# A change to a kernel

A Trainium2 kernel in Tile for eight cores. Each change is traced through the code before it is run; then its result is given, and at the end why.

## The inputs

From the reference program:

~~~python
kernel_name = 'mk_seq_postln_d2_jaxref_r8_812db2'
~~~

The reference program's inputs, by name, type and shape, before any split over the cores:

~~~text
L0_attn_x: bfloat16 [4, 512, 512]
L0_attn_wq: bfloat16 [512, 4096]
L0_attn_wk: bfloat16 [512, 1024]
L0_attn_wv: bfloat16 [512, 1024]
L0_attn_wo: bfloat16 [4096, 512]
L0_ffn_w12: bfloat16 [1024, 512]
L0_ffn_b12: bfloat16 [1024]
L0_ffn_w3: bfloat16 [512, 512]
L0_ffn_b3: bfloat16 [512]
L1_attn_w_attn: bfloat16 [512, 1536]
L1_attn_b_attn: bfloat16 [1536]
L1_attn_w_proj: bfloat16 [512, 512]
L1_attn_b_proj: bfloat16 [512]
L1_ffn_w12: bfloat16 [1024, 512]
L1_ffn_b12: bfloat16 [1024]
L1_ffn_w3: bfloat16 [512, 512]
L1_ffn_b3: bfloat16 [512]
~~~

## The kernel

This version passes the check below.

~~~python
import math
import ml_dtypes
import numpy as np
import concourse.bass as bass
import concourse.tile as tile
from concourse import mybir
from concourse.libnrt import (
    TRN2_NUM_CORES_PER_NODE,
    PhysicalAddress,
    get_dma_mask_from_physical,
    logical_to_physical_core_id,
)
BF = mybir.dt.bfloat16
F32 = mybir.dt.float32
ACTF = mybir.ActivationFunctionType
OP = mybir.AluOpType
PE, ACT, DVE, POOL, SP = (
    mybir.EngineType.PE,
    mybir.EngineType.Activation,
    mybir.EngineType.DVE,
    mybir.EngineType.Pool,
    mybir.EngineType.SP,
)
EPS = 1e-5
C8 = ("core_a", "core_b", "hbm")
def input_shard_spec():
    spec = {"L0_attn_x": (("core_a", "core_b"), None, None), "L0_attn_wo": ("hbm", None)}
    for n in "qkv":
        spec[f"L0_attn_w{n}"] = (None, "hbm")
    for l in range(2):
        spec[f"L{l}_ffn_w12"] = (C8, None)
        spec[f"L{l}_ffn_w3"] = (C8, None)
    return spec
def _consts():
    half = 64
    inv = 10000.0 ** (-np.arange(half, dtype=np.float64) / half)
    pos = np.arange(512, dtype=np.float64)
    ang = pos[None, :] * inv[:, None]
    cos = np.tile(np.cos(ang), (2, 1))
    sin = np.tile(np.sin(ang), (2, 1))
    i = np.arange(128)
    low = (i[:, None] <= i[None, :]).astype(np.float64)
    upp = (i[:, None] > i[None, :]).astype(np.float64)
    slopes = (2.0 ** (-0.25)) ** np.arange(1, 33, dtype=np.float64)
    def wtab(delta):
        return np.exp(slopes[None, :] * (i[:, None] + delta - 64.0))
    bf, fp = [], []
    off = {}
    for par in range(2):
        sg = np.concatenate([sin[:64], -sin[64:]], 0)
        parts = [
            ("ident", np.eye(128)), ("cos", cos), ("sin", sg),
            ("low", low), ("upp", upp),
            ("w0", wtab(0)), ("w3", wtab(-384 if par == 0 else -128)),
            ("w4", wtab(-256)), ("w5", wtab(-128)),
        ]
        o = 0
        for n, a in parts:
            off[n] = (o, a.shape[1])
            o += a.shape[1]
        bf.append(np.concatenate([a for _, a in parts], 1))
        vm = np.zeros((128, 4))
        for v in range(4):
            vm[:, v] = ((i % 64) // 16 == v) / 16.0
        fparts = [("vm", vm), ("sa", np.full((128, 1), 1.0 - par)), ("sb", np.full((128, 1), float(par))),
                  ("mhalf", np.full((128, 1), -0.5))]
        o = 0
        for n, a in fparts:
            off[n] = (o, a.shape[1])
            o += a.shape[1]
        fp.append(np.concatenate([a for _, a in fparts], 1))
    return (np.stack(bf).astype(np.float32).astype(ml_dtypes.bfloat16),
            np.stack(fp).astype(np.float32), off)
def kernel(tc: tile.TileContext, ins: dict, outs: list) -> None:
    nc = tc.nc
    out = outs[0]
    cbf, cfp, off = _consts()
    cbf_d = nc.inline_tensor(cbf, name="cbf")
    cfp_d = nc.inline_tensor(cfp, name="cfp")
    NB, NF = cbf.shape[2], cfp.shape[2]
    pid = nc.partition_id()
    par = pid % 2
    from contextlib import ExitStack
    with ExitStack() as ctx:
        sb = ctx.enter_context(tc.tile_pool(name="sb", bufs=1))
        wk2 = ctx.enter_context(tc.tile_pool(name="wk2", bufs=2))
        ps_cm = tc.tile_pool(name="ps", bufs=2, space=bass.MemoryType.PSUM)
        ps = ps_cm.__enter__()
        l0w = ctx.enter_context(tc.tile_pool(name="l0w", bufs=1))
        l0_cm = tc.tile_pool(name="l0", bufs=2)
        l0 = l0_cm.__enter__()
        l0a_cm = tc.tile_pool(name="l0a", bufs=1)
        l0a = l0a_cm.__enter__()
        x = ins["L0_attn_x"]
        xs = sb.tile([128, 4, 512], BF, name="xs")
        cb = sb.tile([128, NB], BF, name="cb")
        cf = sb.tile([128, NF], F32, name="cf")
        def cst(n):
            o, w = off[n]
            return (cf if n in ("vm", "sa", "sb", "mhalf") else cb)[:, o:o + w]
        c1 = off["cos"][0]
        c2 = off["low"][0]
        wk = l0a.tile([128, 4, 512], BF, name="wk")
        wv = l0a.tile([128, 4, 512], BF, name="wv")
        wq = [l0a.tile([128, 4, 512], BF, name=f"wq{g}") for g in range(4)]
        wo = l0w.tile([128, 16, 512], BF, name="wo")
        nc.scalar.dma_start(out=cb[:, 0:c1], in_=cbf_d[0, :, 0:c1])
        for j in range(2):
            (nc.sync, nc.scalar)[j].dma_start(out=xs[:, 2 * j:2 * j + 2, :],
                                              in_=x[0, j * 256:(j + 1) * 256, :].rearrange("(a i) c -> i a c", a=2))
        nc.sync.dma_start(out=wk[:], in_=ins["L0_attn_wk"].rearrange("(k i) c -> i k c", i=128))
        nc.scalar.dma_start(out=cb[:, c1:c2], in_=cbf_d[0, :, c1:c2])
        nc.sync.dma_start(out=wq[0][:], in_=ins["L0_attn_wq"][:, 0:512].rearrange("(k i) c -> i k c", i=128))
        nc.sync.dma_start(out=wv[:], in_=ins["L0_attn_wv"].rearrange("(k i) c -> i k c", i=128))
        for g in range(1, 4):
            nc.sync.dma_start(out=wq[g][:], in_=ins["L0_attn_wq"][:, g * 512:(g + 1) * 512].rearrange("(k i) c -> i k c", i=128))
        nc.scalar.dma_start(out=cb[:, c2:NB], in_=cbf_d[bass.ds(par, 1), :, c2:NB].rearrange("a p n -> (a p) n"))
        nc.scalar.dma_start(out=cf[:], in_=cfp_d[bass.ds(par, 1), :, :].rearrange("a p n -> (a p) n"))
        xo = sb.tile([128, 2, 512], BF, name="xo")
        for i in range(2):
            nc.scalar.dma_start(out=xo[:, i, :], in_=x[0, bass.ds((384 - par * 128) if i else par * 128, 128), :])
        ident = cst("ident")
        wn = l0a.tile([128, 2, 2, 512], BF, name="wn")
        for l in range(2):
            nc.sync.dma_start(out=wn[:, l, 0, :], in_=ins[f"L{l}_ffn_w12"][:, :])
            nc.sync.dma_start(out=wn[0:64, l, 1, :], in_=ins[f"L{l}_ffn_w3"][:, :])
        nc.sync.dma_start(out=wo[:], in_=ins["L0_attn_wo"].rearrange("(h d) c -> d h c", d=128))
        brow = sb.tile([128, 4, 1024], BF, name="brow")
        nc.gpsimd.memset(brow[:], 0.0)
        onesrow = sb.tile([128, 128], BF, name="onesrow")
        nc.gpsimd.memset(onesrow[:], 1.0)
        wap = sb.tile([128, 4, 2048], BF, name="wap")
        bqk = sb.tile([128, 4], BF, name="bqk")
        bqkf = sb.tile([128, 4], F32, name="bqkf")
        for l in range(2):
            nc.sync.dma_start(out=brow[0:1, l, :], in_=ins[f"L{l}_ffn_b12"][None, :])
            nc.sync.dma_start(out=brow[0:1, 2, l * 512:(l + 1) * 512], in_=ins[f"L{l}_ffn_b3"][None, :])
        nc.sync.dma_start(out=wap[:, :, 0:1536], in_=ins["L1_attn_w_attn"].rearrange("(k i) c -> i k c", i=128))
        with nc.allow_non_contiguous_dma(reason="bias columns"):
            nc.sync.dma_start(out=bqk[:], in_=ins["L1_attn_b_attn"][0:512].rearrange("(t i) -> i t", i=128))
        nc.sync.dma_start(out=brow[0:1, 3, 0:512], in_=ins["L1_attn_b_attn"][1024:1536][None, :])
        nc.sync.dma_start(out=brow[0:1, 3, 512:1024], in_=ins["L1_attn_b_proj"][None, :])
        nc.sync.dma_start(out=wap[:, :, 1536:2048], in_=ins["L1_attn_w_proj"].rearrange("(k i) c -> i k c", i=128))
        nc.gpsimd.tensor_copy(bqkf[:], bqk[:])
        x1 = sb.tile([128, 2, 512], BF, name="x1")
        x2 = sb.tile([128, 2, 512], BF, name="x2")
        x3 = sb.tile([128, 2, 512], BF, name="x3")
        x4 = sb.tile([128, 2, 512], BF, name="x4")
        wsh = sb.tile([128, 2, 768], BF, name="wsh")
        wall = sb.tile([128, 8, 1536], BF, name="wall")
        def mm(o, a, b, start, stop, **kw):
            return nc.tensor.matmul(o, a, b, start=start, stop=stop, **kw)
        def ln_stats(psum):
            st = wk2.tile([128, 6], F32, name="lnst")
            mv = wk2.tile([128, 2], F32, name="lnmv")
            rs = wk2.tile([128, 1], F32, name="lnrs")
            nc.vector.bn_stats(st[:], psum)
            nc.vector.bn_aggr(mv[:], st[:])
            nc.gpsimd.tensor_scalar(rs[:], mv[:, 1:2], EPS, None, op0=OP.add)
            nc.gpsimd.tensor_tensor(rs[:], rs[:], cst("mhalf"), op=OP.pow)
            return psum, mv, rs
        def ln_apply(h, dst):
            psum, mv, rs = h
            nc.vector.tensor_scalar(dst, psum, mv[:, 0:1], rs[:], op0=OP.subtract, op1=OP.mult)
        NODE = TRN2_NUM_CORES_PER_NODE
        def phys(node4):
            return [logical_to_physical_core_id(lg, node4, trn_type="TRN2") for lg in range(NODE)]
        same = phys(0) == phys(1)
        def arms(engines):
            for arm in tc.SwitchCoreId(engines, n=NODE if same else 4 * NODE):
                table = phys(arm.node_id_4 & 1)
                me = arm.pa.phys
                lg = table.index(me)
                yield lg % 8, me, table[lg - lg % 8:lg - lg % 8 + 8]
        def pair_exchange(pieces, outs_):
            with tc.collective(replica_groups=[list(range(8))], shared_outs=outs_, sems=1, alternate_barrier_sems=True) as cc:
                for r, me, chip in arms([POOL]):
                    to = chip[r ^ 1]
                    mask = get_dma_mask_from_physical(me, to)
                    assert bin(mask).count("1") == 16, hex(mask)
                    pa = PhysicalAddress.from_phys(to)
                    cc.remote_dma_fused([bass.RemoteDMATransfer(dma_engine_mask=mask, pieces=[
                        ([a], [bass.Dst(d, rid=pa.rid, pnc=pa.pnc, write_sem=cc.sems[0].sem)]) for a, d in pieces(r)])])
                cc.wait_inc(cc.sems[0], 16, acquire=outs_)
        part = sb.tile([128, 4, 512], BF, name="part")
        rx = sb.tile([128, 2, 512], BF, name="rx")
        xT = l0a.tile([128, 4, 512], BF, name="xT")
        for j in range(4):
            tp = ps.tile([128, 4, 128], BF, name="pj")
            for k in range(4):
                nc.tensor.transpose(tp[:, k, :], xs[:, j, k * 128:(k + 1) * 128], ident)
            (nc.vector.tensor_copy if j % 2 == 0 else nc.scalar.copy)(xT[:, :, j * 128:(j + 1) * 128], tp[:])
        v1 = l0w.tile([128, 4, 4, 129], BF, name="v1")
        nc.gpsimd.memset(v1[:, :, :, 128], 1.0)
        at = l0w.tile([128, 4, 4, 4, 128], BF, name="at")
        kr = l0w.tile([128, 4, 512], BF, name="kr")
        qr = [l0w.tile([128, 4, 512], BF, name=f"qr{g}") for g in range(4)]
        def rope(ps_, dst, pool):
            c, s = cst("cos"), cst("sin")
            qb_ = l0.tile([128, 512], BF, name="rq")
            u = l0.tile([128, 512], BF, name="ru")
            w = l0.tile([128, 512], BF, name="rw_")
            nc.scalar.copy(qb_[:], ps_)
            nc.vector.tensor_tensor(u[:], qb_[:], c, op=OP.mult)
            nc.vector.tensor_tensor(w[64:128], qb_[0:64], s[0:64], op=OP.mult)
            nc.vector.tensor_tensor(w[0:64], qb_[64:128], s[64:128], op=OP.mult)
            (nc.gpsimd if pool else nc.vector).tensor_tensor(dst, u[:], w[:], op=OP.add)
        def proj_k(g):
            pk = ps.tile([128, 512], F32, name="pj")
            for k in range(4):
                mm(pk[:], wk[:, k, g * 128:(g + 1) * 128], xT[:, k, :], k == 0, k == 3)
            rope(pk[:], kr[:, g, :], g > 0)
        def proj_q(g, hi):
            pq = ps.tile([128, 512], F32, name="pj")
            for k in range(4):
                mm(pq[:], wq[g][:, k, hi * 128:(hi + 1) * 128], xT[:, k, :], k == 0, k == 3)
            rope(pq[:], qr[g][:, hi, :], g > 0 and hi == 2)
        def proj_v(j):
            pvv = ps.tile([128, 512], F32, name="pj")
            for k in range(4):
                mm(pvv[:], xT[:, k, j * 128:(j + 1) * 128], wv[:, k, :], k == 0, k == 3)
            nc.scalar.copy(v1[:, j, :, 0:128], pvv[:].rearrange("i (v d) -> i v d", v=4))
        def share(l):
            tp = ps.tile([128, 768], BF, name="pj")
            for k in range(4):
                nc.tensor.transpose(tp[:, k * 128:(k + 1) * 128], wn[:, l, 0, k * 128:(k + 1) * 128], ident)
            for k in range(4):
                nc.tensor.transpose(tp[:, 512 + k * 64:512 + (k + 1) * 64], wn[0:64, l, 1, k * 128:(k + 1) * 128], ident[0:64, 0:64])
            nc.vector.tensor_copy(wsh[:, l, :], tp[:])
        def gather_ffn():
            with tc.collective(replica_groups=[list(range(8))], shared_outs=[wall[:]], sems=1, alternate_barrier_sems=True) as cc:
                inc = cc.remote_dma_broadcast_einops(wall[:], wsh[:].rearrange("p l c -> p (l c)"),
                                                     remote_sem=cc.sems[0], repeat="R p f -> S p R f")
                cc.wait_inc(cc.sems[0], inc, acquire=[wall[:]])
        ptd, and_ = {}, {}
        def scores(g, b):
            for i, j in enumerate([b] if b == 0 else [b, b - 1]):
                s = ps.tile([128, 4, 128], F32, name="s")
                mm(s[:], kr[:, g, j * 128:(j + 1) * 128], qr[g][:, :, b * 128:(b + 1) * 128], True, True)
                pt = l0.tile([128, 4, 128], BF, name=f"pt{i}", bufs=3)
                nc.scalar.activation(pt[:], s[:], ACTF.Exp, scale=128.0 ** -0.5)
                nc.gpsimd.affine_select(pt[:], pt[:], pattern=[[0, 4], [-1 if i else 1, 128]],
                                        compare_op=OP.is_gt if i else OP.is_ge, fill=0.0, base=0,
                                        channel_multiplier=1 if i else -1)
                ptd[g, b, j] = pt
        def pv(g, b):
            keys = [b] if b == 0 else [b, b - 1]
            an = and_[g, b] = l0.tile([128, 4, 128], BF, name="an")
            for gp in range(2):
                po = ps.tile([128, 2, 129], F32, name="po", bufs=3)
                for gi in range(2):
                    for i, j in enumerate(keys):
                        mm(po[:, gi, :], ptd[g, b, j][:, gp * 2 + gi, :], v1[:, j, g, :], i == 0, i == len(keys) - 1)
                rc = l0.tile([128, 2], F32, name="rc")
                nc.vector.reciprocal(rc[:], po[:, :, 128])
                nc.vector.tensor_tensor(an[:, gp * 2:gp * 2 + 2, :], po[:, :, 0:128], rc[:, :, None].to_broadcast((128, 2, 128)), op=OP.mult)
        def att(g, b):
            tr = ps.tile([128, 4, 128], BF, name="tr", bufs=1)
            for c in range(4):
                nc.tensor.transpose(tr[:, c, :], and_[g, b][:, c, :], ident)
            nc.scalar.copy(at[:, b, g, :, :], tr[:])
        ORDER = (1, 0, 2, 3)
        acc = {}
        def wo_mm(b, lo, hi):
            if lo == 0:
                acc[b] = ps.tile([128, 512], F32, name="pj")
            for h in range(lo, hi):
                mm(acc[b][:], at[:, b, h // 4, h % 4, :], wo[:, h, :], h == 0, h == 15)
            if hi == 16:
                nc.scalar.copy(part[:, b, :], acc[b][:])
        def wo_exchange(i):
            blks = ORDER[2 * i:2 * i + 2]
            pair_exchange(lambda r: [(part[:, blks[r % 2], :], rx[:, i, :])], [rx[:, i, :]])
        steps = [(g, b) for g in range(4) for b in ORDER]
        fill = {}
        for g in range(3):
            n = 4 * g
            fill[n] = [lambda g=g: proj_q(g + 1, 1)]
            fill[n + 1] = [lambda g=g: proj_q(g + 1, 2), lambda g=g: proj_q(g + 1, 3)]
            fill[n + 2] = [lambda g=g: proj_k(g + 2)] if g < 2 else []
            fill[n + 3] = [lambda g=g: proj_q(g + 2, 0)] if g < 2 else []
        fill[6] += [lambda: share(0)]
        fill[7] += [lambda: share(1), gather_ffn]
        fill[10] = [lambda: wo_mm(1, 0, 4)]
        fill[11] = [lambda: wo_mm(1, 4, 8)]
        fill[12] = [lambda: wo_mm(1, 8, 12)]
        fill[13] = [lambda: wo_mm(0, 0, 6)]
        fill[14] = [lambda: wo_mm(0, 6, 9)]
        fill[15] = [lambda: wo_mm(1, 12, 16), lambda: wo_mm(0, 9, 12)]
        with tc.manual_schedule(engines={PE, ACT, DVE}):
            proj_k(0)
            for hi in range(4):
                proj_q(0, hi)
            for j in range(2):
                proj_v(j)
            scores(*steps[0])
            proj_k(1)
            for j in range(2, 4):
                proj_v(j)
            proj_q(1, 0)
            for n, st in enumerate(steps):
                if n + 1 < 16:
                    scores(*steps[n + 1])
                for f in fill[n]:
                    f()
                pv(*st)
                if n:
                    att(*steps[n - 1])
            att(*steps[15])
            wo_mm(0, 12, 16)
        wo_exchange(0)
        l0a_cm.__exit__(None, None, None)
        l0_cm.__exit__(None, None, None)
        l1 = ctx.enter_context(tc.tile_pool(name="l1", bufs=1, reuse_waits="tile"))
        wk3 = ctx.enter_context(tc.tile_pool(name="wk3", bufs=2, reuse_waits="tile"))
        def trans(src, name, pool, pname, act):
            tp = pool.tile([128, 4, 128], BF, name=pname)
            for k in range(4):
                nc.tensor.transpose(tp[:, k, :], src[:, k * 128:(k + 1) * 128], ident)
            d = wk3.tile([128, 4, 128], BF, name=name)
            if act:
                nc.scalar.copy(d[:], tp[:])
            else:
                nc.vector.tensor_copy(d[:], tp[:])
            return d
        def norm1(i):
            y = ps.tile([128, 512], F32, name="s") if i == 0 else pso.tile([128, 512], F32, name="o")
            own = part[:, bass.ds(par if i == 0 else 3 - par, 1), :]
            mm(y[:], ident, xo[:, i, :], True, False)
            mm(y[:], ident, own.rearrange("p a c -> p (a c)"), False, False)
            mm(y[:], ident, rx[:, i, :], False, True)
            return ln_stats(y[:])
        def ffn_h(l, u, xt, ms=range(4), hu=None):
            if hu is None:
                hu = psh.tile([128, 4, 128], F32, name="h")
            for m in ms:
                for k in range(4):
                    mm(hu[:, m, :], wall[:, u * 4 + m, l * 768 + k * 128:l * 768 + (k + 1) * 128], xt[:, k, :], k == 0, False)
                mm(hu[:, m, :], brow[:, l, (u * 4 + m) * 128:(u * 4 + m + 1) * 128], onesrow[:], False, True)
            return hu
        def flat(ap):
            return ap.rearrange("i t q -> i (t q)")
        def ffn_g(h0):
            th = wk3.tile([128, 512], BF, name="th")
            g = wk3.tile([128, 512], BF, name="g")
            nc.scalar.activation(th[:], flat(h0[:]), ACTF.Tanh, scale=0.5)
            nc.vector.scalar_tensor_tensor(g[:], th[:], 1.0, flat(h0[:]), op0=OP.add, op1=OP.mult)
            return g
        def ffn_x4(g, h1):
            x4T = wk3.tile([128, 4, 128], BF, name="x4T")
            nc.vector.scalar_tensor_tensor(flat(x4T[:]), g[:], 0.5, flat(h1[:]), op0=OP.mult, op1=OP.mult)
            return x4T
        def residual(xin, brow_):
            o = pso.tile([128, 512], F32, name="o")
            mm(o[:], ident, xin, True, False)
            mm(o[:], onesrow[:], brow_, False, False)
            return o
        def ffn_o(l, o, x4T):
            for m in range(4):
                mm(o[:], x4T[:, m, :], wall[:, :, l * 768 + 512 + m * 64:l * 768 + 512 + (m + 1) * 64], False, m == 3)
            return ln_stats(o[:])
        kT = l1.tile([128, 2, 4, 128], BF, name="kT")
        vt = l1.tile([128, 2, 512], BF, name="vt")
        rk = l1.tile([128, 2, 4, 128], BF, name="rk")
        rv = l1.tile([128, 2, 512], BF, name="rv")
        qb = l1.tile([128, 2, 4, 128], BF, name="qb")
        qm = l1.tile([128, 2, 4, 4, 128], BF, name="qm")
        qX = l1.tile([128, 4, 4, 128], BF, name="qX")
        def proj_qk(u, xt):
            pp = psh.tile([128, 4, 128], F32, name="h")
            for t in range(4):
                for k in range(4):
                    mm(pp[:, t, :], wap[:, k, u * 512 + t * 128:u * 512 + (t + 1) * 128], xt[:, k, :], k == 0, k == 3)
            return pp
        def qkv(b, xt, before_q=None):
            pk = proj_qk(1, xt)
            nc.scalar.copy(kT[:, b, :, :], pk[:])
            pv_ = pso.tile([128, 512], F32, name="o")
            mm(pv_[:], onesrow[:], brow[:, 3, 0:512], True, False)
            for k in range(4):
                mm(pv_[:], xt[:, k, :], wap[:, k, 1024:1536], False, k == 3)
            nc.scalar.copy(vt[:, b, :], pv_[:])
            if before_q:
                before_q()
            pq = proj_qk(0, xt)
            nc.vector.tensor_tensor(qb[:, b, :, :], pq[:], bqkf[:][:, :, None].to_broadcast((128, 4, 128)), op=OP.add)
            for v in range(4):
                vm = cst("vm")[:, v:v + 1]
                if v == 3 and b == 0:
                    nc.scalar.activation(qm[:, b, :, v, :], qb[:, b, :, :], ACTF.Copy, scale=vm)
                else:
                    nc.vector.tensor_scalar(qm[:, b, :, v, :], qb[:, b, :, :], vm, None, op0=OP.mult)
        def weighted(i, vsrc, wn_, eng):
            w = l1.tile([128, 32, 18], BF, name=f"vw{i}")
            wc = cst(wn_)
            nc.gpsimd.memset(w[:, :, 17], 1.0)
            nc.gpsimd.tensor_copy(w[:, :, 16], wc)
            eng.tensor_tensor(w[:, :, 0:16], vsrc.rearrange("i (h d) -> i h d", d=16),
                              wc[:, :, None].to_broadcast((128, 32, 16)), op=OP.mult)
            return w
        def l1_scores(t, q, ksrc, mask):
            s = pss.tile([128, 2, 4, 128], F32, name="s")
            for r in range(2):
                mm(s[:, r, :, :], ksrc[r * 64:(r + 1) * 64, t, :], q[r * 64:(r + 1) * 64], True, True)
            pt = wk3.tile([128, 2, 4, 128], BF, name="pt", bufs=3)
            nc.scalar.activation(pt[:], s[:], ACTF.Exp)
            if mask:
                nc.vector.tensor_tensor(pt[:, 0], pt[:, 0], cst("low")[:, None, :].to_broadcast((128, 4, 128)), op=OP.mult)
                nc.gpsimd.affine_select(pt[:, 1], pt[:, 1], pattern=[[0, 4], [1, 128]], compare_op=OP.is_ge, fill=0.0, base=0, channel_multiplier=-1)
            return pt
        def l1_pv(av, t, pt, vw, first, last):
            for hh in range(8):
                mm(av[:, hh, :], pt[:, hh // 4, hh % 4, :], vw[:, t * 8 + hh, :], first and hh == 0, last, skip_group_check=True)
        ao = l1.tile([128, 2, 512], BF, name="ao")
        oF = l1.tile([128, 4, 8, 18], F32, name="oF")
        oX = l1.tile([128, 4, 8, 18], F32, name="oX")
        oC = l1.tile([128, 2, 4, 8, 18], F32, name="oC")
        def finish(b, t, base):
            oc = oC[:, b, t]
            nc.vector.scalar_tensor_tensor(oc.rearrange("i h d -> i (h d)"), oX[:, t].rearrange("i h d -> i (h d)"), cst(("sb", "sa")[b]),
                                           base.rearrange("i h d -> i (h d)"), op0=OP.mult, op1=OP.add)
            rw = wk3.tile([128, 8], F32, name="rw")
            nc.vector.reciprocal(rw[:], oc[:, :, 16])
            nc.vector.tensor_tensor(ao[:, b, t * 128:(t + 1) * 128].rearrange("i (h d) -> i h d", d=16),
                                    oc[:, :, 0:16], rw[:, :, None].to_broadcast((128, 8, 16)), op=OP.mult)
        def proj(o, aT):
            for k in range(4):
                mm(o[:], aT[:, k, :], wap[:, k, 1536:2048], False, k == 3)
            return ln_stats(o[:])
        def warm(dst, n, cols=512):
            for _ in range(n):
                mm(dst[:, 0:cols], ident, cst("cos")[:, 0:cols], True, True)
        with tc.manual_schedule(engines={PE, ACT, DVE}):
            wo_mm(2, 0, 16)
            ln = norm1(0)
            wo_mm(3, 0, 10)
            ln_apply(ln, x1[:, 0, :])
            xtF = trans(x1[:, 0, :], "xt", ps, "s", True)
            wo_mm(3, 10, 16)
        wo_exchange(1)
        ps_cm.__exit__(None, None, None)
        pss = ctx.enter_context(tc.tile_pool(name="pss", bufs=2, space=bass.MemoryType.PSUM, reuse_waits="tile"))
        psh = ctx.enter_context(tc.tile_pool(name="psh", bufs=2, space=bass.MemoryType.PSUM, reuse_waits="tile"))
        pso = ctx.enter_context(tc.tile_pool(name="pso", bufs=2, space=bass.MemoryType.PSUM, reuse_waits="tile"))
        with tc.manual_schedule(engines={PE, ACT, DVE}):
            h0 = ffn_h(0, 0, xtF)
            gF = ffn_g(h0)
            h1 = ffn_h(0, 1, xtF)
            lnL = norm1(1)
            x4F = ffn_x4(gF, h1)
            o = residual(x1[:, 0, :], brow[:, 2, 0:512])
            ln_apply(lnL, x1[:, 1, :])
            lnF = ffn_o(0, o, x4F)
            xtL = trans(x1[:, 1, :], "xt", pso, "o", True)
            h0 = ffn_h(0, 0, xtL)
            ln_apply(lnF, x2[:, 0, :])
            gL = ffn_g(h0)
            h1 = ffn_h(0, 1, xtL)
            xtF = trans(x2[:, 0, :], "xt2", pso, "o", True)
            x4L = ffn_x4(gL, h1)
            o = residual(x1[:, 1, :], brow[:, 2, 0:512])
            lnL = ffn_o(0, o, x4L)
            qkv(0, xtF, lambda: ln_apply(lnL, x2[:, 1, :]))
        pair_exchange(lambda r: [(flat(kT[:, 0, :, :]), flat(rk[:, 0, :, :])), (vt[:, 0, :], rv[:, 0, :])], [rk[:, 0], rv[:, 0]])
        with tc.manual_schedule(engines={PE, ACT, DVE}):
            xtL = trans(x2[:, 1, :], "xt2", pso, "o", True)
            vwF = weighted(0, vt[:, 0, :], "w0", nc.vector)
            pts = [l1_scores(0, qm[:, 0, 0], kT[:, 0], True)]
            qkv(1, xtL)
            for t in range(1, 4):
                pts.append(l1_scores(t, qm[:, 0, t], kT[:, 0], True))
                av = pso.tile([128, 8, 18], F32, name="o")
                l1_pv(av, t - 1, pts[t - 1], vwF, True, True)
                nc.vector.tensor_copy(oF[:, t - 1], av[:])
        pair_exchange(lambda r: [(flat(kT[:, r % 2, :, :]), flat(rk[:, 1, :, :])), (vt[:, r % 2, :], rv[:, 1, :])], [rk[:, 1], rv[:, 1]])
        with tc.manual_schedule(engines={PE, ACT, DVE}):
            vw2 = weighted(2, vt[:, 0, :], "w3", nc.gpsimd)
            vw3 = weighted(3, rv[:, 0, :], "w4", nc.gpsimd)
            vwL = weighted(1, vt[:, 1, :], "w0", nc.gpsimd)
            for t in range(4):
                nc.vector.tensor_copy(qX[:, t], qm[:, bass.ds(1 - par, 1), t].rearrange("i a v q -> i (a v) q"))
            vwX = weighted(4, rv[:, 1, :], "w5", nc.vector)
            jobs = [(0, 3, None)]
            jobs += [("X", t, l) for t, l in zip(range(4), range(4))]
            jobs += [(n, t, None) for t in range(4) for n in (2, 3, 1)]
            st = {}
            def tail(k):
                kind, t, _ = jobs[k]
                if kind == "X":
                    nc.vector.tensor_copy(oX[:, t], st["av"][:])
                    finish(0, t, oF[:, t])
                elif kind == 0:
                    nc.vector.tensor_copy(oF[:, 3], st["av"][:])
                elif kind == 1:
                    finish(1, t, st["av"])
            def c_trans():
                st["aT"] = trans(ao[:, 0, :], "aT", psh, "h", False)
            def c_proj():
                st["o"] = psh.tile([128, 512], F32, name="h")
                mm(st["o"][:], ident, x2[:, 0, :], True, False)
                mm(st["o"][:], onesrow[:], brow[:, 3, 512:1024], False, False)
                st["ln"] = proj(st["o"], st["aT"])
            def c_ln():
                ln_apply(st["ln"], x3[:, 0, :])
            def c_trans2():
                st["xt"] = trans(x3[:, 0, :], "xt", psh, "h", False)
            def c_h(u, ms):
                st["h", u] = ffn_h(1, u, st["xt"], ms, st.get(("h", u)))
            def c_g():
                st["g"] = ffn_g(st["h", 0])
            def c_x4():
                st["x4"] = ffn_x4(st["g"], st["h", 1])
            def c_o():
                st["o"] = psh.tile([128, 512], F32, name="h")
                mm(st["o"][:], ident, x3[:, 0, :], True, False)
                mm(st["o"][:], onesrow[:], brow[:, 2, 512:1024], False, False)
                st["ln"] = ffn_o(1, st["o"], st["x4"])
            def c_out():
                ln_apply(st["ln"], x4[:, 0, :])
            extra = {6: [c_trans], 7: [c_proj], 10: [c_ln], 11: [c_trans2], 12: [lambda: c_h(0, (0, 1))],
                     13: [lambda: c_h(0, (2, 3)), c_g], 14: [lambda: c_h(1, (0, 1))], 15: [lambda: c_h(1, (2, 3)), c_x4]}
            pending = pts[3]
            def sc(k):
                kind, t, _ = jobs[k]
                if kind == "X":
                    return l1_scores(t, qX[:, t], rk[:, 1], False)
                return l1_scores(t, qm[:, 1, t], {1: kT[:, 1], 2: kT[:, 0], 3: rk[:, 0]}[kind], kind == 1)
            for k, (kind, t, _) in enumerate(jobs):
                nxt = sc(k + 1) if k + 1 < len(jobs) else None
                for f in extra.get(k, []):
                    f()
                if kind in (0, "X", 2):
                    st["av"] = pso.tile([128, 8, 18], F32, name="o")
                l1_pv(st["av"], t, pending, {0: vwF, "X": vwX, 1: vwL, 2: vw2, 3: vw3}[kind], kind in (0, "X", 2), kind in (0, "X", 1))
                tail(k)
                pending = nxt
            c_o()
            aT = trans(ao[:, 1, :], "aT", pso, "o", False)
            o = residual(x2[:, 1, :], brow[:, 3, 512:1024])
            lnL = proj(o, aT)
            c_out()
            ln_apply(lnL, x3[:, 1, :])
            xt = trans(x3[:, 1, :], "xt", pso, "o", False)
            h0 = ffn_h(1, 0, xt)
            g = ffn_g(h0)
            h1 = ffn_h(1, 1, xt)
            x4L = ffn_x4(g, h1)
            o = residual(x3[:, 1, :], brow[:, 2, 512:1024])
            ln_apply(ffn_o(1, o, x4L), x4[:, 1, :])
        ev0 = l1.tile([128, 8, 512], BF, name="ev0")
        every = [ev0, wap[:].rearrange("p k c -> p (k c)")[:, 0:4096].rearrange("p (r c) -> p r c", r=8)]
        for b in range(2):
            with tc.collective(replica_groups=[list(range(8))], shared_outs=[every[b][:]], sems=1, alternate_barrier_sems=True) as cc:
                for r, me, chip in arms([POOL, SP, ACT]):
                    if r == 0:
                        n = sum(bin(get_dma_mask_from_physical(chip[q], me)).count("1") for q in range(1, 8))
                        nc.sync.dma_start(out=out[0, (0, 3)[b] * 128:(0, 3)[b] * 128 + 128, :], in_=x4[:, b, :])
                        cc.wait_entry_barrier(synchronizes=[every[b][:]])
                        cc.wait_inc(cc.sems[0], n, acquire=[every[b][:]])
                        ov = out.rearrange("q (k p) c -> p q k c", p=128)
                        ev = every[b][:].rearrange("p (q s) c -> p q s c", s=2)
                        nc.scalar.dma_start(out=ov[:, :, (1, 2)[b], :], in_=ev[:, :, 1, :])
                        nc.sync.dma_start(out=ov[:, 1:4, (0, 3)[b], :], in_=ev[:, 1:4, 0, :])
                    else:
                        pa = PhysicalAddress.from_phys(chip[0])
                        cc.remote_dma_fused([bass.RemoteDMATransfer(
                            dma_engine_mask=get_dma_mask_from_physical(me, chip[0]), src=x4[:, b, :],
                            dst=bass.Dst(every[b][:, r, :], rid=pa.rid, pnc=pa.pnc, write_sem=cc.sems[0].sem))])
~~~

## The check

Each version is built for the chip and then run in the instruction-level simulator with its race detector on. The run must end, and the outputs must be finite and agree with the reference within bounds. A version can fail by a data race, a semaphore race, a deadlock, NaN or inf, wrong values, a read of memory that it has not written, or a refusal by the build. The simulator fills memory that was never written with NaN and refuses most reads of bytes that still belong to an earlier tile. Tile gives a tile its slot at its first write; tiles of one tag take their slots in the order in which the code first writes them, while other ready work may be reordered; a deadlock over slots is found when the kernel is built.

## Change 1, to the kernel above

~~~diff
--- before.py
+++ after.py
@@ -84,6 +84,7 @@
     with ExitStack() as ctx:
         sb = ctx.enter_context(tc.tile_pool(name="sb", bufs=1))
         wk2 = ctx.enter_context(tc.tile_pool(name="wk2", bufs=2))
+        pso = ctx.enter_context(tc.tile_pool(name="pso", bufs=2, space=bass.MemoryType.PSUM))
         ps_cm = tc.tile_pool(name="ps", bufs=2, space=bass.MemoryType.PSUM)
         ps = ps_cm.__enter__()
         l0w = ctx.enter_context(tc.tile_pool(name="l0w", bufs=1))
@@ -182,7 +183,7 @@
                     cc.remote_dma_fused([bass.RemoteDMATransfer(dma_engine_mask=mask, pieces=[
                         ([a], [bass.Dst(d, rid=pa.rid, pnc=pa.pnc, write_sem=cc.sems[0].sem)]) for a, d in pieces(r)])])
                 cc.wait_inc(cc.sems[0], 16, acquire=outs_)
-        part = sb.tile([128, 4, 512], BF, name="part")
+        part = sb.tile([128, 2, 512], BF, name="part")
         rx = sb.tile([128, 2, 512], BF, name="rx")
         xT = l0a.tile([128, 4, 512], BF, name="xT")
         for j in range(4):
@@ -192,7 +193,7 @@
             (nc.vector.tensor_copy if j % 2 == 0 else nc.scalar.copy)(xT[:, :, j * 128:(j + 1) * 128], tp[:])
         v1 = l0w.tile([128, 4, 4, 129], BF, name="v1")
         nc.gpsimd.memset(v1[:, :, :, 128], 1.0)
-        at = l0w.tile([128, 4, 4, 4, 128], BF, name="at")
+        at = [l0w.tile([128, 4, 4, 128], BF, name=f"at{g}") for g in range(4)]
         kr = l0w.tile([128, 4, 512], BF, name="kr")
         qr = [l0w.tile([128, 4, 512], BF, name=f"qr{g}") for g in range(4)]
         def rope(ps_, dst, pool):
@@ -247,7 +248,7 @@
             keys = [b] if b == 0 else [b, b - 1]
             an = and_[g, b] = l0.tile([128, 4, 128], BF, name="an")
             for gp in range(2):
-                po = ps.tile([128, 2, 129], F32, name="po", bufs=3)
+                po = ps.tile([128, 2, 129], F32, name="po")
                 for gi in range(2):
                     for i, j in enumerate(keys):
                         mm(po[:, gi, :], ptd[g, b, j][:, gp * 2 + gi, :], v1[:, j, g, :], i == 0, i == len(keys) - 1)
@@ -255,22 +256,27 @@
                 nc.vector.reciprocal(rc[:], po[:, :, 128])
                 nc.vector.tensor_tensor(an[:, gp * 2:gp * 2 + 2, :], po[:, :, 0:128], rc[:, :, None].to_broadcast((128, 2, 128)), op=OP.mult)
         def att(g, b):
-            tr = ps.tile([128, 4, 128], BF, name="tr", bufs=1)
+            tr = pso.tile([128, 4, 128], BF, name="o")
             for c in range(4):
                 nc.tensor.transpose(tr[:, c, :], and_[g, b][:, c, :], ident)
-            nc.scalar.copy(at[:, b, g, :, :], tr[:])
+            nc.scalar.copy(at[g][:, b, :, :], tr[:])
         ORDER = (1, 0, 2, 3)
+        mine = (par, 3 - par)
+        theirs = (1 - par, 2 + par)
         acc = {}
-        def wo_mm(b, lo, hi):
+        def wo_mm(own, i, lo, hi, name="pj"):
             if lo == 0:
-                acc[b] = ps.tile([128, 512], F32, name="pj")
+                acc[bool(own), i] = (pso if name == "o" else ps).tile([128, 512], F32, name=name)
+                if own:
+                    mm(acc[bool(own), i][:], ident, xo[:, i, :], True, False)
+            blk = (mine if own else theirs)[i]
             for h in range(lo, hi):
-                mm(acc[b][:], at[:, b, h // 4, h % 4, :], wo[:, h, :], h == 0, h == 15)
-            if hi == 16:
-                nc.scalar.copy(part[:, b, :], acc[b][:])
+                mm(acc[bool(own), i][:], at[h // 4][:, bass.ds(blk, 1), h % 4, :].rearrange("p a q -> p (a q)"), wo[:, h, :],
+                   h == 0 and not own, h == 15 and not own)
+            if hi == 16 and not own:
+                nc.scalar.copy(part[:, i, :], acc[bool(own), i][:])
         def wo_exchange(i):
-            blks = ORDER[2 * i:2 * i + 2]
-            pair_exchange(lambda r: [(part[:, blks[r % 2], :], rx[:, i, :])], [rx[:, i, :]])
+            pair_exchange(lambda r: [(part[:, i, :], rx[:, i, :])], [rx[:, i, :]])
         steps = [(g, b) for g in range(4) for b in ORDER]
         fill = {}
         for g in range(3):
@@ -281,12 +287,12 @@
             fill[n + 3] = [lambda g=g: proj_q(g + 2, 0)] if g < 2 else []
         fill[6] += [lambda: share(0)]
         fill[7] += [lambda: share(1), gather_ffn]
-        fill[10] = [lambda: wo_mm(1, 0, 4)]
-        fill[11] = [lambda: wo_mm(1, 4, 8)]
-        fill[12] = [lambda: wo_mm(1, 8, 12)]
-        fill[13] = [lambda: wo_mm(0, 0, 6)]
-        fill[14] = [lambda: wo_mm(0, 6, 9)]
-        fill[15] = [lambda: wo_mm(1, 12, 16), lambda: wo_mm(0, 9, 12)]
+        fill[10] = [lambda: wo_mm(0, 0, 0, 4)]
+        fill[11] = [lambda: wo_mm(0, 0, 4, 8)]
+        fill[12] = [lambda: wo_mm(0, 0, 8, 12)]
+        fill[13] = [lambda: wo_mm(1, 0, 0, 6)]
+        fill[14] = [lambda: wo_mm(1, 0, 6, 9)]
+        fill[15] = [lambda: wo_mm(1, 0, 9, 12)]
         with tc.manual_schedule(engines={PE, ACT, DVE}):
             proj_k(0)
             for hi in range(4):
@@ -307,7 +313,7 @@
                 if n:
                     att(*steps[n - 1])
             att(*steps[15])
-            wo_mm(0, 12, 16)
+            wo_mm(0, 0, 12, 16)
         wo_exchange(0)
         l0a_cm.__exit__(None, None, None)
         l0_cm.__exit__(None, None, None)
@@ -324,10 +330,7 @@
                 nc.vector.tensor_copy(d[:], tp[:])
             return d
         def norm1(i):
-            y = ps.tile([128, 512], F32, name="s") if i == 0 else pso.tile([128, 512], F32, name="o")
-            own = part[:, bass.ds(par if i == 0 else 3 - par, 1), :]
-            mm(y[:], ident, xo[:, i, :], True, False)
-            mm(y[:], ident, own.rearrange("p a c -> p (a c)"), False, False)
+            y = acc[True, i]
             mm(y[:], ident, rx[:, i, :], False, True)
             return ln_stats(y[:])
         def ffn_h(l, u, xt, ms=range(4), hu=None):
@@ -431,17 +434,19 @@
             for _ in range(n):
                 mm(dst[:, 0:cols], ident, cst("cos")[:, 0:cols], True, True)
         with tc.manual_schedule(engines={PE, ACT, DVE}):
-            wo_mm(2, 0, 16)
+            wo_mm(1, 0, 12, 16)
+            wo_mm(0, 1, 0, 10)
             ln = norm1(0)
-            wo_mm(3, 0, 10)
+            wo_mm(0, 1, 10, 16)
+        wo_exchange(1)
+        with tc.manual_schedule(engines={PE, ACT, DVE}):
+            wo_mm(1, 1, 0, 4, "o")
             ln_apply(ln, x1[:, 0, :])
             xtF = trans(x1[:, 0, :], "xt", ps, "s", True)
-            wo_mm(3, 10, 16)
-        wo_exchange(1)
+            wo_mm(1, 1, 4, 16)
         ps_cm.__exit__(None, None, None)
         pss = ctx.enter_context(tc.tile_pool(name="pss", bufs=2, space=bass.MemoryType.PSUM, reuse_waits="tile"))
         psh = ctx.enter_context(tc.tile_pool(name="psh", bufs=2, space=bass.MemoryType.PSUM, reuse_waits="tile"))
-        pso = ctx.enter_context(tc.tile_pool(name="pso", bufs=2, space=bass.MemoryType.PSUM, reuse_waits="tile"))
         with tc.manual_schedule(engines={PE, ACT, DVE}):
             h0 = ffn_h(0, 0, xtF)
             gF = ffn_g(h0)
~~~

### Trace

1. The hunks, in order.
   - A PSUM pool `pso` (2 bufs) opens before `ps`.
   - `part` shrinks from 4 to 2 blocks.
   - `at` becomes four tiles `at0`..`at3`, each `[128,4,4,128]`.
   - `po` drops from `bufs=3` to the pool's 2.
   - `att` takes `tr` from `pso` tag `o` and writes `at[g][:, b]`.
   - `wo_mm` picks its block by register (`mine`, `theirs`). The own sum starts from `xo` and is not copied out. The exchange sends `part[:, i]`.
   - The fill entries 10..15 and the call after `att(*steps[15])` are renumbered, and `fill[15]` keeps only one of its two calls.
   - `norm1` adds only `rx` to `acc[True, i]`.
   - The block after exchange 0 is reordered around `wo_exchange(1)`, and the late `pso` is removed.

2. PSUM space. In the first phase `pso` holds 2 banks, and `ps` holds `pj` 2, `s` 2 and `po` 2, where `[128,2,129]` F32 is 1032 bytes and is padded to one bank. The `tr` tag is gone from `ps`, so the total is 8 of 8. After `ps_cm.__exit__`, `pss` takes 2 tiles of 4 KiB, which is 4 banks. With `psh` 2 and `pso` 2 this is again 8. In SBUF, `part` falls by 2 KiB and the four `at` tiles equal the old one.

3. Does the block choice pair up between cores? For par 0, `mine` is (0, 3) and `theirs` is (1, 2). For par 1, `mine` is (1, 2) and `theirs` is (0, 3). An even core sends block 1, then block 2, and its partner `r ^ 1` owns exactly those. The odd core sends 0, then 3. `xo` loads rows at `par*128` and `384 - par*128`, which are the same blocks as `mine`. All register values lie in 0..3 of the four blocks in `at[g]`, so no access leaves the tile.

4. Are the attention blocks written before `wo_mm` reads them? `att(*steps[n - 1])` runs at the end of step n, so at `fill[n]` steps 0..n-2 have been traced.
   - `fill[10]` reads heads 0..3, that is `at[0]`, from steps 0..3.
   - `fill[11]` reads `at[1]`, whose steps 4..7 are traced.
   - `fill[12]` reads heads 8..11 of `at[2]`. Steps 8 (block 1), 9 (block 0) and 10 (block 2) are traced. Block 3 (step 11) is not, but `1 - par` names only block 0 or 1.
   - `fill[13]` reads heads 0..5, `fill[14]` heads 6..8, and `fill[15]` heads 9..11.
   - Heads 12..15 are read only after `att(*steps[15])`.

   No chosen block is unwritten. If the tracker takes the register slice as the whole block axis, the later copy of block 3 into `at[2]` only waits for matmuls that precede it in program order.

5. The operand itself: `at[h // 4][:, bass.ds(blk, 1), h % 4, :]` is `[128,1,128]`, with a step of 512 on the single-count axis. Merging it gives `[128,128]` with unit step. The unchanged `qm[:, bass.ds(1 - par, 1), t].rearrange("i a v q -> i (a v) q")` merges such a single axis whose step is also not contiguous (2048 against 4 × 128). Partitions stay in dim 0, as the Trainium skill's SBUF page requires. A register slice already fed TensorE as the moving operand in the old `norm1`. It now feeds the stationary operand, and the printed lines show no restriction against that.

6. Accumulation flags. For a partner sum, h = 0 has `start=True` and h = 15 has `stop=True`. For an own sum, `mm(acc, ident, xo, True, False)` opens the group, every head matmul has both flags false, and `norm1` closes with `rx` and `stop=True`. The total is xo plus 16 heads plus rx, the same sum as before with one rounding to bf16 fewer. Each sum has a bank to itself, so no other `start` clears its bits. This is the rule of the Trainium skill's PSUM page on `first_mm` and the zero region.

7. Slots of `pj`. The last projections are in `fill[9]`. The first write of `acc[False,0]` is in `fill[10]` and of `acc[True,0]` in `fill[13]`, which fills both slots. `share` ran at 6 and 7. `acc[False,1]` is first written after the block, once `nc.scalar.copy(part[:, 0, :], ...)` has read `acc[False,0]`. That copy waits only for heads 12..15, which come earlier on PE. `acc[True,0]` stays live until `ln_apply(ln, ...)`, and no further `pj` tile follows. No cycle here.

8. Slots of `o`. Sixteen `tr` tiles rotate over 2 slots, each released by an ACT copy in program order. Then `acc[True,1]` takes one slot at `wo_mm(1, 1, 0, 4, "o")`. After it, `residual` takes the other, and `trans(x1[:, 1, :], ..., pso, "o")` needs the slot of `acc[True,1]`. That slot is freed by `ln_apply(lnL, x1[:, 1, :])`, traced just before. Its inputs are `rx[:, 1]` and the pool statistics, neither of which needs the transpose. The later order of `o` tiles is as it was.

9. Can `po` with 2 buffers stall? One `pv` writes two tiles. The first of the next `pv` waits for DVE's reciprocal and multiply of the previous one. DVE's ops ahead of those are ropes or `share` copies, whose PE work was issued earlier. All waits point backward in program order.

10. The exchanges. Exchange 0 now needs `part[:, 0]`, written after `wo_mm(0, 0, 12, 16)`. PE reaches `norm1(0)` and waits for `rx[:, 0]`. The data that the partner sends is only its own `part[:, 0]`, issued before its wait, so for these data neither core waits on the other in a ring. Exchange 1 needs `part[:, 1]`, whose last six heads follow `norm1(0)`, and exchange 0 has then arrived. Writing `part[:, 1]` touches other bytes than those sent in exchange 0. Pool runs the `ln_stats` ops before or after exchange 1, and the exchange does not consume them. The collectives keep their count and order, so the alternation of barrier semaphores is unchanged, and each exchange still waits for 16.

11. Bank lifetimes at the pool change. `acc[True,0]` sits in `ps` and is last read by `ln_apply` before `ps` closes. `acc[True,1]` must survive the close, and it is in `pso`, which is now opened in `ctx`. Its last head matmuls, `wo_mm(1, 1, 4, 16)`, come before `norm1(1)` on the same PE queue. The Trainium skill's TensorE page states that matmuls start and complete in program order. The DVE reads of the sum depend on the final `rx` matmul.

12. Weighing. No step finds a missing writer, a lost wait or a ring of waits. The riskiest new access is the register-selected stationary operand in `wo_mm`, which reads `at[2]` while block 3 is still unwritten. It is closed by `theirs = (1 - par, 2 + par)` and `mine = (par, 3 - par)`, which at i = 0 name only blocks 0 and 1. What remains is a possible builder limit on such an operand, which the printed lines do not show. The forecast is a pass.

Verdict before the run: it passes the check (chance of passing: 84 in 100).

### Result

The version passed the check.

## Why change 1 passed

A near version deadlocked:

~~~text
concourse.bass_interp.DeadlockException: Deadlock detected!
Core 0, ins I-2161, BassTilePoolBoundary (release boundary of pool ps) from kernel.py::446 deadlocked waiting for instruction I-2232, InstTensorScalarPtr from kernel.py::164 to complete in instruction I-2161
Core 0, ins I-2161, BassTilePoolBoundary (release boundary of pool ps) from kernel.py::446 deadlocked waiting for instruction I-2219, InstMatmult from kernel.py::152 to complete in instruction I-2161
Core 0, ins I-2161, BassTilePoolBoundary (release boundary of pool ps) from kernel.py::446 deadlocked waiting for instruction I-2223, InstBNStats from kernel.py::157 to complete in instruction I-2161
[cut]
~~~

From that version to this one (the hunks that bear on the fault; 2 others are left out):

~~~diff
--- before.py
+++ after.py
@@ -85,4 +85,5 @@
         sb = ctx.enter_context(tc.tile_pool(name="sb", bufs=1))
         wk2 = ctx.enter_context(tc.tile_pool(name="wk2", bufs=2))
+        pso = ctx.enter_context(tc.tile_pool(name="pso", bufs=2, space=bass.MemoryType.PSUM))
         ps_cm = tc.tile_pool(name="ps", bufs=2, space=bass.MemoryType.PSUM)
         ps = ps_cm.__enter__()
@@ -266,5 +267,5 @@
         def wo_mm(own, i, lo, hi, name="pj"):
             if lo == 0:
-                acc[bool(own), i] = ps.tile([128, 512], F32, name=name) if name != "po" else ps.tile([128, 512], F32, name="po", bufs=3)
+                acc[bool(own), i] = (pso if name == "o" else ps).tile([128, 512], F32, name=name)
                 if own:
                     mm(acc[bool(own), i][:], ident, xo[:, i, :], True, False)
@@ -440,5 +441,5 @@
         wo_exchange(1)
         with tc.manual_schedule(engines={PE, ACT, DVE}):
-            wo_mm(1, 1, 0, 4, "po")
+            wo_mm(1, 1, 0, 4, "o")
             ln_apply(ln, x1[:, 0, :])
             xtF = trans(x1[:, 0, :], "xt", ps, "s", True)
@@ -447,5 +448,4 @@
         pss = ctx.enter_context(tc.tile_pool(name="pss", bufs=2, space=bass.MemoryType.PSUM, reuse_waits="tile"))
         psh = ctx.enter_context(tc.tile_pool(name="psh", bufs=2, space=bass.MemoryType.PSUM, reuse_waits="tile"))
-        pso = ctx.enter_context(tc.tile_pool(name="pso", bufs=2, space=bass.MemoryType.PSUM, reuse_waits="tile"))
         with tc.manual_schedule(engines={PE, ACT, DVE}):
             h0 = ffn_h(0, 0, xtF)
~~~

The rule comes from the near version's message: the release boundary of a pool waits for readers and writers of its tiles, including those that come after the close in the code. The easiest place to break is the own sum for the second block. `wo_mm(1, 1, 0, 4, "o")` opens it before `ps_cm.__exit__`, but `norm1(1)` finishes it only afterwards.

In the near version that sum was a `ps` tile, tag `po`. The boundary I-2161 then waited for I-2219 (InstMatmult), I-2223 (InstBNStats) and I-2232 (InstTensorScalarPtr). All three have higher ids than the boundary. They are likely the `rx` matmul, `bn_stats` of `ln_stats`, and `ln_apply(lnL, x1[:, 1, :])`.

The list is cut, so the other half is likely. `pss` and `psh` can take banks only once `ps` releases them, and `ffn_h(0, 0, xtF)` writes `psh` tiles on PE ahead of `norm1(1)` under `manual_schedule`. PE waits for the boundary, and the boundary waits for a later PE matmul.

Here `pso` is entered in `ctx` before `ps`, and `(pso if name == "o" else ps).tile(...)` puts the sum there. The first own sum stays in `ps`, but `ln_apply(ln, x1[:, 0, :])` reads it before the close. The original kernel was safe because `norm1(1)` allocated `y` from a `pso` opened after the close and began and ended the sum there.

The trace in hindsight. The forecast was right. Step 11 decided it: the second own sum "must survive the close, and it is in `pso`, which is now opened in `ctx`". Step 8 adds that its slot is freed by `ln_apply(lnL, x1[:, 1, :])` before the next `o` transpose needs it.

Step 10 is false in "each exchange still waits for 16": `cc.wait_inc` only declares the count, and the later `rx` matmul waits.

Step 12 calls the stationary operand "the riskiest new access"; the near version's run puts the sharper risk at the pool close. The doubt left in steps 5 and 12 about a register-selected stationary operand is settled for the builder and simulator; no run on a chip is shown.

To carry over. When a PSUM sum is started earlier so that it spans the close of a pool, check that its tile lives in a pool that outlasts its last reader. Otherwise the release waits on that late work, which can deadlock where `manual_schedule` queues it behind writers of the pools that reuse those banks.
